# A change to a kernel

A Trainium2 kernel in Tile. Each change is traced through the code before it is run; then its result is given, and at the end why.

## The inputs

From the reference program:

~~~python
kernel_name = 'mk_gnn_resnorm_d1_gnn_r8_b42399'
_drawn_inputs = setup_inputs
def setup_inputs(seed: int=0):
    np.random.seed(seed)
    _w = jnp.asarray
    def _rec_inputs():
        import jax
        import jax.numpy as jnp
        _gk = jax.random.key(seed)
        x = -0.000202 + 1 * jax.random.normal(jax.random.fold_in(_gk, 1), (12500, 128), jnp.float32)
        _s = jax.random.randint(jax.random.fold_in(_gk, 2), (200000,), 0, 12500, jnp.int32)
        _d = jax.random.randint(jax.random.fold_in(_gk, 3), (200000,), 0, 12500, jnp.int32)
        _loop = jnp.arange(12500, dtype=jnp.int32)
        src = jnp.concatenate([_s, _d, _loop])
        dst = jnp.concatenate([_d, _s, _loop])
        _o = jnp.argsort(dst, stable=True)
        src = src[_o]
        dst = dst[_o]
        return (x, src, dst)
    x, src, dst = _rec_inputs()
    def _L0_gnn_setup():
        import jax, jax.numpy as jnp
        import numpy as np
        N_NODES = 6250
        N_EDGES = 100000
        IN_FEAT = 128
        OUT_FEAT = 128
        key = jax.random.key(seed)
        ks = jax.random.split(key, 9)
        s = 1.0 / np.sqrt(IN_FEAT)
        return {'x': jax.random.normal(ks[0], (N_NODES, IN_FEAT), dtype=jnp.float32), 'src': jax.random.randint(ks[1], (N_EDGES,), 0, N_NODES), 'dst': jax.random.randint(ks[2], (N_EDGES,), 0, N_NODES), 'W1': jax.random.uniform(ks[3], (IN_FEAT, OUT_FEAT), jnp.float32, -s, s), 'b1': jax.random.uniform(ks[4], (OUT_FEAT,), jnp.float32, -s, s), 'W2': jax.random.uniform(ks[5], (OUT_FEAT, 1), jnp.float32, -s, s), 'b2': jax.random.uniform(ks[6], (1,), jnp.float32, -s, s), 'W4': jax.random.uniform(ks[7], (IN_FEAT, OUT_FEAT), jnp.float32, -s, s), 'b4': jax.random.uniform(ks[8], (OUT_FEAT,), jnp.float32, -s, s)}
    _L0_gnn_all = _L0_gnn_setup()
    _L0_gnn_in = {k: v for k, v in _L0_gnn_all.items() if k in ('W1', 'b1', 'W2', 'b2', 'W4', 'b4')}
    del _L0_gnn_all
    return {'x': x, 'src': src, 'dst': dst, 'L0_gnn_W1': _L0_gnn_in['W1'], 'L0_gnn_b1': _L0_gnn_in['b1'], 'L0_gnn_W2': _L0_gnn_in['W2'], 'L0_gnn_b2': _L0_gnn_in['b2'], 'L0_gnn_W4': _L0_gnn_in['W4'], 'L0_gnn_b4': _L0_gnn_in['b4']}
def setup_inputs(seed=0):
    import zlib
    import numpy as np
    out = dict(_drawn_inputs(seed))
    spreads = {}
    factors = {'L0_gnn_b1': 26.638}
    for name, (base, spread) in spreads.items():
        noise = np.random.default_rng([zlib.crc32(name.encode()), seed]).standard_normal(out[name].shape)
        drawn = base * np.exp(spread * noise) if base else spread * noise
        out[name] = jnp.asarray(drawn.astype(out[name].dtype))
    for name, factor in factors.items():
        out[name] = (out[name] * factor).astype(out[name].dtype)
    return out
~~~

## The kernel

This version passes the check below. Parts that the changes do not touch are left out, as marked.

~~~python
from contextlib import ExitStack, contextmanager
import concourse.bass as bass
import concourse.tile as tile
from concourse import mybir
from concourse.bass import IndirectOffsetOnAxis, ds
from concourse.masks import make_identity
from concourse._compat import with_exitstack
F32 = mybir.dt.float32
BF16 = mybir.dt.bfloat16
F16 = mybir.dt.float16
I32 = mybir.dt.int32
U16 = mybir.dt.uint16
AF = mybir.ActivationFunctionType
OP = mybir.AluOpType
AX = mybir.AxisListType
SP = mybir.EngineType.SP
IN_ORDER = {mybir.EngineType.PE, mybir.EngineType.DVE, mybir.EngineType.Activation}
P = 128
D = 128
K = 8
J = K // 2
# ... lines 22 to 35 stand in the diff
LB = 5
NH = 4
NX = NH // 2
FIRST = P // K
# ... lines 40 to 50 stand in the diff
LEADS = tuple(range(8))
OPENING = ((0,), (1, 7), (2, 6), (3, 5), (4,))
NU = 4
BP = J * P
RW = BP + HK
# ... lines 56 to 65 stand in the diff
BPL = BL // 2
# ... lines 67 to 75 stand in the diff
@with_exitstack
def gnn_resnorm(
    ctx: ExitStack,
# ... lines 79 to 84 left out
    W2: bass.AP,
# ... lines 86 to 89 left out
):
    nc = tc.nc
    N = x.shape[0]
    E = src.shape[0]
    E1 = PLAIN * BE
    NS = PLAIN - (E1 - E) // CE
    NF = PLAIN + (E - E1) // CE
    TAIL = E - E1 - (NF - PLAIN) * CE
    NK = NS // SUB
# ... lines 99 to 105 stand in the diff
    while n0 < N:
        t = max(1, (N - n0) // P)
        p_ = min(P, (N - n0) // t)
        chunks.append((n0, p_, t))
        n0 += p_ * t
    const = ctx.enter_context(tc.tile_pool(name="const", bufs=1))
    dram = ctx.enter_context(tc.tile_pool(name="dram", bufs=1, space=bass.MemoryType.DRAM))
    z = dram.tile([N, 2 * D], F32, name="z")
    ep = ctx.enter_context(tc.tile_pool(name="edges", bufs=1))
    pp = ctx.enter_context(tc.tile_pool(name="placed", bufs=2))
    sets = [(s0, min(S2, NS - s0), min(S2, NF - s0)) for s0 in range(PLAIN, NS, S2)]
    placed = {0: (const.tile([P, K, PLAIN], I32, name="src0"),
                  const.tile([P, K, PLAIN], BF16, name="rel0"), None)}
# ... lines 119 to 126 left out
    def load(i):
# ... lines 128 to 131 left out
        dp = ep.tile([P, 1], I32, name="dp")
# ... lines 133 to 144 left out
        with nc.allow_non_contiguous_dma(reason="each block's and each part's first dst"):
            for h in range(LISTS):
                at = slice(h * S2, h * S2 + n)
                nc.sync.dma_start(bb[at], bass.AP(
                    tensor=dst.tensor, offset=dst.offset + e0, ap=[[SUB * CE, n // SUB], [0, SUB], [1, 1]]))
                nc.sync.dma_start(dp[at], bass.AP(
                    tensor=dst.tensor, offset=dst.offset + e0, ap=[[CE, n], [1, 1]]))
        return es, ed, bb, dp
# ... lines 153 to 163 stand in the diff
    base_r = early(NS, I32)[0:1, :]
    x2_buf = [early(D) for _ in range(W0)]
    for t in x2_buf:
        nc.vector.memset(t, 0.0)
    def load_bases(c0, c1):
        e0, step = (c0 * BE, BE) if c0 < PLAIN else (E1, CE)
        with nc.allow_non_contiguous_dma(reason="each part's first dst"):
            nc.sync.dma_start(base_r[:, c0:c1], bass.AP(
                tensor=dst.tensor, offset=dst.offset + e0, ap=[[0, 1], [step, c1 - c0]]))
# ... lines 173 to 187 left out
    load_bases(PLAIN, NS)
    wni = const.tile([P, 2, D], F32, name="wni")
    wneg = wni[:, 0, :]
    ident = wni[:, 1, :]
    make_identity(nc, ident)
    rows = {}
    for name, v in (("w2_r", W2), ("b4_r", b4)):
        rows[name] = const.tile([P, D], F32, name=name)
        nc.sync.dma_start(
            rows[name], bass.AP(tensor=v.tensor, offset=v.offset, ap=[[0, P], [1, D]]))
# ... lines 198 to 203 stand in the diff
    ident_b = const.tile([P, P], BF16, name="ident_b")
    iota_row = const.tile([P, P], F32, name="iota_row")
    nc.gpsimd.iota(iota_row, pattern=[[1, P]], base=0, channel_multiplier=0,
                   allow_small_or_imprecise_dtypes=True)
    iota_p = const.tile([P, 1], F32, name="iota_p")
    nc.gpsimd.iota(iota_p, pattern=[[0, 1]], base=0, channel_multiplier=1,
                   allow_small_or_imprecise_dtypes=True)
    lag = const.tile([P, P], F32, name="lag")
# ... lines 212 to 223 left out
    for i, t in enumerate(terms):
        at = slice(i * HALF // 2, i * HALF // 2 + 1)
        nc.vector.tensor_copy(b4_t[at], t[at])
        nc.vector.memset(third[at], 1.0)
    eps_c = const.tile([P, 1], F32, name="eps_c")
    nc.vector.memset(eps_c, EPS)
    ones_r = const.tile([1, P], F32, name="ones_r")
    nc.vector.memset(ones_r, 1.0)
    cps = ctx.enter_context(tc.tile_pool(name="ps_c", bufs=1, space=bass.MemoryType.PSUM))
    fix = cps.tile([P, 512], F32, name="fix")
# ... lines 234 to 239 stand in the diff
    assert BE <= NO * RW
    y2_buf = [const.tile([P, D], F32, name=f"y2{i}") for i in range(2 * NY)]
    for i, t in enumerate(y2_buf):
        nc.vector.memset(t, 0.0)
        for h in range(SUB) if i < NY else (1,):
            nc.sync.dma_start(t[h * HALF + SW:h * HALF + SW + 1, :], b1.rearrange("(o d) -> o d", o=1))
    away = const.tile([P, 1], F32, name="away")
    mine = const.tile([P, 1], F32, name="mine")
    less = const.tile([P, 1], F32, name="less")
    shy = const.tile([P, PLAIN // SUB], F32, name="shy")
# ... lines 250 to 254 left out
    def constants():
# ... lines 256 to 262 left out
        nc.vector.tensor_scalar(mine, half, float(SW), None, op0=OP.is_lt)
# ... lines 264 to 269 left out
        nc.vector.tensor_scalar(node_c, iota_p, float(HT), None, op0=OP.mult)
# ... lines 271 to 276 left out
        nc.vector.tensor_scalar(area_c, iota_row[:, :HR], -float(AREA), float(HR * AREA),
                                op0=OP.mult, op1=OP.add)
        return nodes, (apart, most, area_c)
    wxh_all = const.tile([P, 2 * SUB * HQ, AW], F32, name="wxh")
    wxh_buf = [wxh_all[:, i * SUB * HQ:(i + 1) * SUB * HQ, :] for i in range(2)]
    xT_all = const.tile([P, HX, HK], F32, name="xT")
    xT_flat = xT_all.rearrange("p j e -> p (j e)")
    xT_buf = [xT_flat[:, i * G * P:(i + 1) * G * P].rearrange("p (g e) -> p g e", e=P)
              for i in range(2)]
    wxe_buf = [xT_flat[:, 2 * G * P + i * K * AW:2 * G * P + (i + 1) * K * AW]
               .rearrange("p (k d) -> p k d", d=AW) for i in range(2)]
# ... lines 288 to 294 stand in the diff
    def pairs(s):
        return J if s < NF else JT
    def slots(s):
# ... lines 298 to 314 left out
    def gather(s):
        (src_i, _, _), i = set_of(s)
        for k in slots(s):
# ... lines 318 to 322 left out
            if s < NH and 0 <= at < len(table_steps):
                waits.append((table_steps[at], mybir.DependencyClass.Sync))
            if k == 0 and s in paced:
                waits.append((paced[s], mybir.DependencyClass.Sync))
# ... lines 327 to 330 left out
            gathers.append(ins)
    base_b = const.tile([1, NK], I32, name="base_b")
    base_f = early(NS)[0:1, :]
    first_c = xT_flat[:, late_at:late_at + NS]
    base_c = xT_flat[:, late_at + NS:late_at + 2 * NS].rearrange("p (b h) -> p b h", h=SUB)
    base_cs = base_c.rearrange("p b h -> p (b h)")
# ... lines 337 to 343 stand in the diff
        b0, b1_ = c0 // SUB, c1 // SUB
        nc.vector.tensor_scalar(base_b[:, b0:b1_], base_r[:, c0:c1:SUB], float(N - WB), None,
                                op0=OP.min)
        nc.vector.tensor_scalar(first_b[:, c0:c1], base_r[:, c0:c1], float(N - SW), None,
                                op0=OP.min)
        nc.vector.tensor_copy(base_f[:, c0:c1], base_r[:, c0:c1])
        pb = ps.tile([P, 2 * P * G], F32, name="px")[:, :c1 - c0]
        nc.tensor.matmul(pb, ones_r, base_f[:, c0:c1], start=True, stop=True)
        first = first_c[:, c0:c1]
# ... lines 353 to 383 left out
        pt = ps.tile([P, 2 * P * G], F32, name="px")[:, :n]
# ... lines 385 to 388 left out
    def place_first_dst(s0, m, ps, t):
# ... lines 390 to 397 left out
        nc.scalar.activation(placed[0][1][:, :, s0:s0 + m], r, AF.Copy)
        check(r, WB)
        check(o, SW)
    def place(i, scratch, es, ed, bb, dp):
        s0, n, full = sets[i]
        rows = [slice(0, P)] if full == S2 else [slice(h * S2, h * S2 + full) for h in range(LISTS)]
        lists = [slice(h * S2, h * S2 + n) for h in range(LISTS)]
        apart, most, area_c = hot_c
        v = nc.vector
# ... lines 407 to 413 stand in the diff
        v.tensor_sub(c[:, 2:3], dp, c[:, 2:3])
# ... lines 415 to 421 stand in the diff
                                   op0=OP.add, op1=OP.add)
        yield "s"
        t = ep.tile([P, WL], F32, name="et")
        nc.scalar.activation(t[:, :HL], ed[:, :HL], AF.Identity, scale=float(BIG), bias=c[:, 0:1])
        left = ep.tile([P, WL], F32, name="ew")
        nc.scalar.activation(left[:, :HL], ed[:, :HL], AF.Identity, scale=float(STEP), bias=c[:, 17:18])
        v.memset(left[:, HL:], 0.0)
        loop = float((NOT - 1) * BIG)
        v.tensor_scalar(t[:, HL:], t[:, HL - 1:HL], -loop, None, op0=OP.add)
        v.tensor_scalar(es[:, HL:], ed[:, HL - 1:HL], float(N - 1), None, op0=OP.min)
        C = -(-HL // 2)
# ... lines 433 to 478 left out
        free = ep.tile([P, WL], F32, name="ew")
        hs = free.bitcast(I32)[:, :2 * HKL].rearrange("p (a m) -> p a m", m=HKL)
        low, high = hs[:, 0, :], hs[:, 1, :]
        v.tensor_tensor(
            high.rearrange("p (r e) -> p r e", e=HE), tops,
            area_c.rearrange("p (r o) -> p r o", o=1).to_broadcast([P, HR, HE]), op=OP.subtract)
        hi = free.bitcast(F16)[:, -HKL:]
        hd = ep.tile([P, P * G], F32, name="eq").bitcast(BF16)
        near, far = hd[:, :HK].rearrange("p (l m) -> p l m", l=LISTS), hd[:, HK:HK + HKL]
        v.tensor_scalar(low, high, HOT - 1, None, op0=OP.bitwise_and)
        v.tensor_copy(hi, low)
        v.tensor_scalar(high, high, HOT.bit_length(), (1 << 13) - 1,
                        op0=OP.logical_shift_right, op1=OP.bitwise_and)
# ... lines 492 to 500 stand in the diff
        for q in range(HQ):
            nc.tensor.matmul(pt[:, q, :], hd[:, q * P:(q + 1) * P], ident_b, start=True, stop=True)
        yield "c"
        for q in range(HQ):
            for h in range(LISTS):
                a, e = max(h * HKL - q * P, 0), min((h + 1) * HKL - q * P, P)
                if a < e:
                    nc.scalar.activation(hrel[a:e, :, q], pt[a:e, q, h * S2:(h + 1) * S2], AF.Copy)
        hot_s = dram.tile([HR // RG, S2, LISTS, RG * HE], F16, name=f"hot_s{i}")
        rows_d = dram.tile([S2, RW], BF16, name=f"off_d{i}")
        for h, at in enumerate(lists):
            nc.sync.dma_start(hot_s[:, :n, h, :].rearrange("g p e -> p g e"),
                              hi[at].rearrange("p (g e) -> p g e", e=RG * HE))
            nc.sync.dma_start(
                rows_d[:n, BP:].rearrange("p (l m) -> p l m", l=LISTS)[:, h, :], far[at])
        hots[s0] = hot_s, hrel, n
        yield "s"
# ... lines 518 to 529 stand in the diff
            v.tensor_scalar(mark, mark, -1.0, 1.0, op0=OP.mult, op1=OP.add)
            if j:
                v.tensor_copy(odd[:, :1], c[:, 5:6])
            else:
                v.memset(odd[:, :1], 0.0)
            v.tensor_tensor_scan(odd[:, 1:], mark, keep, c[:, 5:6] if j else 0.0,
                                 op0=OP.mult, op1=OP.add)
            v.tensor_copy(c[:, 5:6], odd[:, m:])
            v.scalar_tensor_tensor(mark, mark, 0.0, odd[:, :m], op0=OP.is_equal, op1=OP.mult,
                                   accum_out=c[:, 6 + j:7 + j])
            v.tensor_add(keep, keep, mark)
            v.scalar_tensor_tensor(w[:, at], t[:, at], float((2 * NOT - 1) * BIG), keep,
                                   op0=OP.min, op1=OP.mult)
            v.tensor_scalar(out_, keep, -1.0, 1.0, op0=OP.mult, op1=OP.add)
            v.tensor_tensor_scan(count, out_, most.to_broadcast([P, m]),
# ... lines 545 to 554 stand in the diff
        v.tensor_add(c[:, 16:17], c[:, 16:17], c[:, 4:5])
        v.tensor_add(c[:, 16:17], c[:, 16:17], c[:, 15:16])
        for r in rows:
            v.tensor_scalar(b[r, 1:2], c[r, 4:5], -1.0, float(WL - BL), op0=OP.mult, op1=OP.add)
# ... lines 559 to 572 stand in the diff
                        op0=OP.logical_shift_right, op1=OP.bitwise_and)
        to = to.rearrange("p (e h) -> p e h", h=2)
        off = ep.tile([P, P * G], F32, name="eq").bitcast(BF16)[:, :BPL]
        nc.scalar.activation(off, to[:, :, 0], AF.Identity, bias=c[:, 1:2])
        for h, at in enumerate(lists):
            nc.sync.dma_start(rows_d[:n, h * BPL:(h + 1) * BPL], off[at])
        yield "k"
        t = ep.tile([P, WL], F32, name="ew")
        nc.scalar.activation(t[:, :BPL], to[:, :, 0], AF.Identity, bias=c[:, 2:3])
        v.tensor_scalar(t[:, BPL:BL], to[:, :, 1], float(NOT), None, op0=OP.is_ge)
# ... lines 583 to 590 left out
        for e, to in ((ends, src_i), (t[:, :BL].rearrange("p (h e) -> p h e", h=2), rel)):
# ... lines 592 to 596 left out
            to = to.rearrange("p (h l k) s -> p h l k s", h=2, l=LISTS)
# ... lines 598 to 603 left out
    with tc.manual_schedule(engines={SP}), tc.tile_pool(name="work", bufs=2) as wp, tc.tile_pool(
        name="ps_y", bufs=2, space=bass.MemoryType.PSUM
    ) as ps_y, tc.tile_pool(
        name="ps_l", bufs=1, space=bass.MemoryType.PSUM
    ) as ps_l:
        parts, blocks = {}, {}
        carry = [None]
        batch = []
        ready = []
        xTs = []
# ... lines 614 to 619 stand in the diff
            turn_y[0] += 1
            if turn_y[0] % 3 == 0:
                return pz.rearrange("p (g d) -> p g d", d=D)
            return ps_y.tile([P, G, D], F32, name="y")
        def wide():
            return ps_l.tile([P, 2 * P * G], F32, name="px")
        def turning():
# ... lines 627 to 633 stand in the diff
                g = at.stop - g0
                for j in range(g0, at.stop):
                    pe = nc.tensor.transpose(px[:, j, :np_], xt[:np_, j, :], ident[:np_, :np_])
                table_steps.append(pe)
                xT = next_xT()
                nc.scalar.activation(xT[:, :g, :np_], px[:, at, :np_], AF.Copy)
                py = y_tile()[:np_, :g]
                for j in range(g):
                    pe = nc.tensor.matmul(py[:, j, :], xT[:, j, :np_], wts[:, 0, :],
# ... lines 643 to 650 left out
        def after(instructions):
            with ExitStack() as stack:
                for i in instructions:
                    stack.enter_context(tc.issue_after(i.ins))
                yield
        def load_block(b):
            base = nc.values_load(base_b[0:1, b:b + 1], engines=[SP], min_val=0, max_val=N - WB,
                                  skip_runtime_bounds_check_because="base_b is at most N - WB")
            xw = wp.tile([P, D], F32, name="xw", bufs=5)
            nc.sync.dma_start(xw[:WB], x[ds(base, WB), :])
# ... lines 661 to 666 stand in the diff
                    first_b[0:1, b * SUB + h:b * SUB + h + 1], engines=[SP], min_val=0, max_val=N - SW,
                    skip_runtime_bounds_check_because="first_b is at most N - SW")
                rows = z[ds(first, SW), :D] if b >= W0 else x[ds(first, SW), :]
                to = y2b if h and b * SUB >= PLAIN else x2
                nc.sync.dma_start(to[h * HALF:h * HALF + SW, :], rows)
            if b * SUB >= PLAIN:
                (_, _, rows_d), i = set_of(b * SUB)
                to_all = wp.tile([P, RW], BF16, name="to_all")
# ... lines 675 to 685 left out
        def window(b):
            d = blocks[b]
            pw = turning()
# ... lines 689 to 694 left out
            pw = turning()
# ... lines 696 to 703 left out
        def load_dst(b):
            for h in range(SUB):
                nc.sync.dma_start(
                    ring(b)[h * HALF:(h + 1) * HALF].bitcast(I32),
                    bass.AP(tensor=dst.tensor, offset=dst.offset + (b * SUB + h) * BE,
                            ap=[[0, HALF], [1, BE]]))
        def plain_one_hots(b):
            oh = ring(b)
            for h in range(SUB):
# ... lines 713 to 732 stand in the diff
            for k0 in range(0, K if s < PLAIN else J, J):
                if s < NH:
                    spread_x(s, k0, copy_x(turn_x(s, k0)))
                    continue
                y = y_tile() if s < PLAIN - 1 else ps_y.tile([P, G, D], F32, name="y")
                d["y"].append(y)
                for j in range(J if s < PLAIN else pairs(s)):
                    nc.tensor.matmul(y[:, j, :], d["oh"][:, (k0 + j) * P:(k0 + j + 1) * P],
                                     y_of(s), start=True, stop=True)
        def turn_x(s, k0):
            px = turning().rearrange("p (k e) -> p k e", e=P)
# ... lines 744 to 746 left out
        def copy_x(px):
            xT = next_xT()
# ... lines 749 to 755 left out
                nc.tensor.matmul(y[:, j, :], d["oh"][:, (k0 + j) * P:(k0 + j + 1) * P],
                                 y_of(s), start=True, stop=False)
# ... lines 758 to 768 left out
        def logits(s):
            zs = rows_of(s)
            lg = parts[s]["lg"] = wp.tile([P, K, 1], F32, name="lg")
# ... lines 772 to 804 left out
        def gate_sums(s):
            wx = wx_of(s)
# ... lines 807 to 811 left out
        def weigh(s):
            zs = rows_of(s)
            if s < PLAIN:
                wx = wx_of(s)
# ... lines 816 to 820 left out
            wx = wx_of(s)[:, :, :D]
            if s < NF:
                xs = zs[:, :KV, D:]
                w, wx = w[:, :KV], wx[:, :KV]
            else:
                xs, w, wx = filled(zs[:, :, D:], s), filled(w, s), filled(wx, s)
            nc.vector.tensor_tensor(wx, xs, w.to_broadcast(list(xs.shape)), op=OP.mult)
        def weigh_rest(s):
            if s < NF:
                wx = wx_of(s)
                for k in range(KV, K):
                    nc.scalar.activation(wx[:, k, :D], rows_of(s)[:, k, D:], AF.Copy,
                                         scale=wx[:, k, D:D + 1])
# ... lines 834 to 836 left out
        newest = [None]
# ... lines 838 to 856 left out
        def hot_tiles(f, x=0):
# ... lines 858 to 860 left out
            for t in range(HT):
                nc.scalar.activation(of[:, t, :], hot_src[:, i % NU, :w], AF.Abs,
                                     bias=nodes[:, t:t + 1])
            nc.scalar.activation(of, of, AF.Relu, scale=-1.0, bias=1.0)
        def hot_products(f, x=0, pd=None):
# ... lines 866 to 872 left out
            to = pd.rearrange("p (m r e) -> p r m e", r=RG, e=HE)
# ... lines 874 to 878 left out
        def hot_out(f, pd):
            i0, g, i1, i = f
            pd = pd.rearrange("p (m l e) -> p m l e", l=LISTS, e=RG * HE)
            to = xT_all.rearrange("p j (l m) -> p j l m", l=LISTS)
            x = g * RG * HE
            a = i0
            while a < i1:
                j = (a - PLAIN) % HX
                m = min(i1 - a, HX - j)
                nc.scalar.activation(to[:, j:j + m, :, x:x + RG * HE], pd[:, a - i0:a - i0 + m], AF.Copy)
                a += m
        def tables():
            for r in range(0, HR, RG):
# ... lines 892 to 931 stand in the diff
            nc.vector.tensor_tensor(
                d["owh"], iota_f.to_broadcast([P, n, WB]),
                hrel[:, j:j + SUB, :].rearrange("p j (q o) -> p (j q) o", o=1).to_broadcast([P, n, WB]),
                op=OP.is_equal)
        def shift(b):
            sh = blocks[b]["sh"] = wp.tile([P, WB], F32, name="sh")
# ... lines 938 to 958 left out
        def add_up(s, halves=(0, 1)):
# ... lines 960 to 964 left out
            wx = wx_of(s)
# ... lines 966 to 971 left out
        def terms_of(s):
            wx = wx_of(s).rearrange("p (h k) d -> p k h d", h=2)
# ... lines 974 to 1007 left out
        def root():
            for sd, mv, of in rooted:
                m = len(of)
                nc.vector.reciprocal(sd[:WB, :m], sd[:WB, :m])
                ready.extend((base, vb[:WB], mv[:WB, j, 0:1], sd[:WB, j:j + 1])
                             for j, (base, vb) in enumerate(of))
            rooted.clear()
        def normalize(b):
            root()
            d = blocks.pop(b)
# ... lines 1018 to 1024 stand in the diff
            nc.vector.scalar_tensor_tensor(
                v[:WB], d["u"], d["deg"], mine, op0=OP.mult, op1=OP.add)
            st = wp.tile([P, nc.vector.BN_STATS_DIM], F32, name="st")
            nc.vector.bn_stats(st[:WB], v[:WB])
            nc.vector.bn_aggr(mv[:WB, i, :], st[:WB])
            of.append((d["base"], v))
# ... lines 1031 to 1037 stand in the diff
            if left < 3:
                root()
            for _ in range(min(1 if left >= 12 else 3, len(ready))):
                base, vb, mean, rstd = ready.pop(0)
                o = wp.tile([P, D], F32, name="o", bufs=2)
                nc.vector.tensor_scalar(o[:WB], vb, mean, rstd, op0=OP.subtract, op1=OP.mult)
                nc.sync.dma_start(out[ds(base, WB), :], o[:WB])
            assert left or not ready
        def fetch(b):
            if b < NK:
# ... lines 1048 to 1070 left out
        where = [lambda: ps_l.tile([P, P * G], F32, name="pa")]
        steps = [place(0, lambda: where[0](), *loaded), "k"]
        def advance(kinds, n=1):
            for _ in range(n):
                if steps[0] is None or steps[1] not in kinds:
                    return
                steps[1] = next(steps[0], None)
                if steps[1] is None:
                    steps[0] = None
# ... lines 1080 to 1082 left out
        rest_of = fetches[len(LEADS):]
        tiled = []
        def tiles_of(group):
            x = 0
            for f in group:
                hot_tiles(f, x)
                tiled.append((f, x))
                x += (f[2] - f[0]) * EP
        def products_of_tiles():
            bank = None
            for f, x in tiled:
                bank, pd = hot_products(f, x, bank)
                opened.append((f, pd))
# ... lines 1096 to 1102 stand in the diff
        def spend(kinds, most=NS):
            while most and credit[0] > 0 and steps[0] is not None and steps[1] in kinds:
                credit[0] -= cost[steps[1]]
                advance(kinds)
                most -= 1
        def early_part(s):
            b, h = divmod(s, SUB)
            if s == 8:
                tables()
            credit[0] = min(credit[0] + 5.5, 5.5) if s < PLAIN - 5 else 200.0
            if s == PLAIN - 4:
                credit[0] = 200.0
# ... lines 1115 to 1121 stand in the diff
                    fetch(b + 2)
                if NY <= b + 1 < W0:
                    window(b + 1)
            elif b and b + 3 < PLAIN // SUB:
# ... lines 1126 to 1131 stand in the diff
            spend("c")
            logits(s)
            ends.append(newest[0])
# ... lines 1135 to 1138 left out
            if s + 1 < NH:
                parts[s + 1]["y"] = []
                spread_x(s + 1, 0, copied.pop())
                xT = copy_x(turn_x(s + 1, J))
# ... lines 1143 to 1145 left out
                if s + 2 < NH:
                    px = turn_x(s + 2, 0)
# ... lines 1148 to 1151 left out
            if tiled:
                products_of_tiles()
            advance("p")
            gate_sums(s)
# ... lines 1156 to 1163 stand in the diff
                normalize(b - 2)
            spend("ksmz")
            if h == 0 and b + 1 < PLAIN // SUB:
                plain_one_hots(b + 1)
# ... lines 1168 to 1175 stand in the diff
            groups.append(fetches[i:i + len(group)])
            for f in groups[-1]:
                last = next((j for j, of in enumerate(groups) if any(e[3] == f[3] - NU for e in of)), -1)
                firsts.setdefault(PLAIN - 9 + last + 1, []).append(f)
# ... lines 1180 to 1199 left out
        where[0] = wide
        with after(done[9]):
            for b in range(NY):
# ... lines 1203 to 1206 left out
        with tc.manual_schedule(engines=IN_ORDER):
            for s in range(PLAIN):
                early_part(s)
# ... lines 1210 to 1215 stand in the diff
                if PLAIN + AHEAD <= s + 3 < NS:
                    paced[s + 3] = newest[0]
# ... lines 1218 to 1224 stand in the diff
                i, loaded = edges.pop(s)
# ... lines 1226 to 1284 stand in the diff
                part(s)
    bad_i = const.tile([P, 1], I32, name="bad_i")
    with tc.tile_pool(name="post_ps", bufs=1, space=bass.MemoryType.PSUM) as pps:
        one = const.tile([P, 1], F32, name="one")
        nc.vector.tensor_reduce(one, bad, AX.X, OP.max)
        pb = pps.tile([P, P], F32, name="pb2")
        nc.tensor.transpose(pb, one.to_broadcast([P, P]), ident)
# ... lines 1292 to 1296 left out
def any_dst(tc, x, out, src, dst, wneg, wts, b1, W2, b2_c, b4, b4_r, ident, iota_row, iota_p, eps_c):
    nc = tc.nc
    N = x.shape[0]
    E = src.shape[0]
    NT = -(-N // P)
    NF = N // P
    NR = (NT + 1) * P
# ... lines 1304 to 1306 left out
    with tc.tile_pool(name="g_dram", bufs=1, space=bass.MemoryType.DRAM) as dram:
        z = dram.tile([NR, 2 * D], F32, name="z")
        acc = dram.tile([NR, AW], F32, name="acc")
        with tc.tile_pool(name="g_pre", bufs=1) as ep:
            ZW = 3 * AW
# ... lines 1312 to 1314 left out
            for c in range(0, NR // P * AW, ZW):
                c1 = min(c + ZW, NR // P * AW)
# ... lines 1317 to 1320 left out
        with tc.tile_pool(name="g_tab", bufs=2) as tp, tc.tile_pool(
            name="g_tab_ps", bufs=2, space=bass.MemoryType.PSUM
        ) as tps:
            for t0, nt, n in groups:
# ... lines 1325 to 1331 left out
                for j in range(nt):
                    px = tps.tile([P, P], F32, name="gpx")
                    nc.tensor.transpose(px[:, :n], xs[:n, j, :], ident[:n, :n])
                    xT = tp.tile([P, P], F32, name="gxT")
# ... lines 1336 to 1340 left out
        with tc.tile_pool(name="gen1", bufs=1) as g1, tc.tile_pool(
            name="gen", bufs=2
        ) as gp, tc.tile_pool(name="gen_ps", bufs=2, space=bass.MemoryType.PSUM) as gps:
# ... lines 1344 to 1348 left out
            w2_r = g1.tile([P, D], F32, name="w2_r")
# ... lines 1350 to 1352 left out
            def block(e0, n_k, n_p):
# ... lines 1354 to 1362 left out
                for k, n in enumerate([n_p] * n_k):
# ... lines 1364 to 1373 left out
                    lg = gp.tile([P, 1], F32, name="glg")
# ... lines 1375 to 1393 left out
                    nc.vector.scalar_tensor_tensor(
                        e[:n, :n], same[:n, :n], 1.0, lower[:n, :n], op0=OP.mult, op1=OP.mult,
                        accum_out=c[:n, 0:1])
# ... lines 1397 to 1399 left out
                    to = gp.tile([P, 1], I32, name="gto")
# ... lines 1401 to 1411 left out
        with tc.tile_pool(name="g_fin", bufs=2) as fp, tc.tile_pool(
            name="g_fin_ps", bufs=2, space=bass.MemoryType.PSUM
        ) as fps:
            for t0, nt, n in groups:
                for j in range(nt):
# ... lines 1417 to 1421 left out
                    px = fps.tile([P, P], F32, name="fpx")
                    nc.tensor.transpose(px[:, :n], xs[:n], ident[:n, :n])
                    xT = fp.tile([P, P], F32, name="fxT")
# ... lines 1425 to 1438 left out
                    mv = fp.tile([P, 2], F32, name="fmv")
                    nc.vector.bn_aggr(mv[:n], st[:n])
                    sd = fp.tile([P, 1], F32, name="fsd")
# ... lines 1442 to 1448 left out
def kernel(**inputs):
# ... lines 1450 to 1454 left out
    for name in _INS:
        a = _np.ascontiguousarray(inputs[name])
        arrays[f"in_{name}_dram"] = a
        args.append(nc.dram_tensor(f"in_{name}_dram", a.shape, mybir.dt.from_np(a.dtype), kind="ExternalInput").ap())
    shape = tuple(inputs['x'].shape)
    args.append(nc.dram_tensor("out_0_dram", shape, F32, kind="ExternalOutput").ap())
# ... lines 1461 to 1464 left out
~~~

## The check

Each version is built for the chip and then run in the instruction-level simulator with its race detector on. The run must end, and the outputs must be finite and agree with the reference within bounds. A version can fail by a data race, a semaphore race, a deadlock, NaN or inf, wrong values, a read of memory that it has not written, or a refusal by the build. The simulator fills memory that was never written with NaN and refuses most reads of bytes that still belong to an earlier tile. Tile gives a tile its slot at its first write; tiles of one tag take their slots in the order in which the code first writes them, while other ready work may be reordered; a deadlock over slots is found when the kernel is built.

## Change 1, to the kernel above

~~~diff
--- before.py
+++ after.py
@@ -22,14 +22,15 @@
 KV = 4
 BE = K * P
 SUB = 2
-WB = 96
-SW = 48
+WB = 104
+SW = 56
+LW = 32
 HALF = 64
 AW = 130
 G = 4
 TC = 8
 TG = 7
-NZ = 7
+NZ = 6
 NW = 4
 EW = NW - 1
 AHEAD = 4
@@ -40,11 +41,11 @@
 MORE = 2
 PLAIN = FIRST + MORE
 HS = 16
-HR = 24
+HR = 32
 HT = 2
 HB = 8
-HX = HB + SUB
-RG = 3
+HX = HB + 1
+RG = 4
 HK = HR * HS
 HQ = HK // P
 HOT = P * HT
@@ -56,10 +57,9 @@
 NO = 2
 NY = 3
 W0 = 3
-LAST = 121
 LISTS = 2
 S2 = P // LISTS
-CE = 1402
+CE = 1532
 HL = CE // LISTS
 WL = HL + 1
 BL = BE // LISTS
@@ -67,9 +67,10 @@
 HE = HS // LISTS
 HKL = HR * HE
 PM = 53
-BIG = 1 << 16
+BIG = 1 << 14
 STEP = (PM + 1) * HOT
-AREA = SW * STEP
+AREA = LW * STEP
+MOVES = 9
 TAKEN = -float(1 << 26)
 NOT = P
 EPS = 1e-5
@@ -99,7 +100,8 @@
     JT = -(-TAIL // (2 * P))
     assert HOT == 256 and PM == 53 and (HR + 1) * AREA < 1 << 24 and CE % LISTS == 0
     assert N < BIG and HR * HOT <= N and len(LEADS) == HR // RG
-    assert HK % P == 0 and HX % SUB == 0 and PLAIN % SUB == 0 and SW < HALF and SUB * HALF == P
+    assert HK % P == 0 and PLAIN % SUB == 0 and SW < HALF and SUB * HALF == P
+    assert HK == P * G and 2 * AW + D + WB <= 512 and LW <= SW
     assert NS == NF + 1 and NS % SUB == 0 and TAIL <= BL and SUB == 2
     chunks = [(n0, P, TC) for n0 in range(0, N - P * TC + 1, P * TC)]
     n0 = len(chunks) * P * TC
@@ -153,11 +155,12 @@
     of_buf = const.tile([P, max(HT * RG * HB * HS, BE)], F32, name="of")
     tabs = const.tile([P, HR, HT, D], F32, name="tabs")
     tabs_flat = tabs.rearrange("p r t d -> p (r t d)")
+    spare_z = tabs_flat[:, HR * HT * D - 2 * K * D:].rearrange("p (k d) -> p k d", d=2 * D)
     used_of = [0]
     def early(n, dtype=F32):
         a = used_of[0]
         used_of[0] = a + -(-n // (2 if dtype == BF16 else 1))
-        assert used_of[0] <= HR * HT * D
+        assert used_of[0] <= HR * HT * D - 2 * K * D
         t = tabs_flat[:, a:used_of[0]]
         return t if dtype == F32 else t.bitcast(dtype)
     src_f = load_first(src, 0, FIRST)
@@ -198,6 +201,8 @@
     b4_r, w2_r = rows["b4_r"], rows["w2_r"]
     b2_c = const.tile([P, 1], F32, name="b2_c")
     nc.sync.dma_start(b2_c, bass.AP(tensor=b2.tensor, offset=b2.offset, ap=[[0, P], [1, 1]]))
+    w2_c = const.tile([P, 1], F32, name="w2_c")
+    nc.sync.dma_start(w2_c, W2)
     nc.sync.dma_start(wts[:, 1, :], W4)
     src_g = load_first(src, FIRST, MORE)
     dst_g = load_first(dst, FIRST, MORE)
@@ -234,6 +239,7 @@
     iota_f = fix[:, :WB].rearrange("p (o m) -> p o m", o=1)
     own_f = fix[:, WB:WB + D]
     w2_b = fix[:, WB + D:WB + 2 * D]
+    lgh = fix[:, 512 - 2 * K - SUB * HQ:512 - 2 * K].rearrange("p (i q) -> p i q", q=HQ)
     gate = fix[:, 512 - 2 * K:].rearrange("p (i k) -> p i k", k=K)
     w2_f = w2_r.rearrange("p (o m) -> p o m", o=1)
     oh_all = const.tile([P, NO * RW], F32, name="oh")
@@ -288,7 +294,7 @@
     for t in wxe_buf:
         nc.vector.memset(t[:, :, D + 1:], 1.0)
     late_at = 2 * G * P + 2 * K * AW
-    assert late_at + 2 * NS <= HX * HK
+    assert late_at + 2 * NS <= HX * HK and WB + 2 * D + 2 * K + SUB * HQ <= 512
     hot_src = const.tile([P, NU, RG * HB * HS], F16, name="hot_src")
     hots = {}
     zbuf = [const.tile([P, K, 2 * D], F32, name=f"zbuf{i}") for i in range(NZ)]
@@ -337,7 +343,7 @@
     first_b = const.tile([1, NS], I32, name="first_b")
     step_c = const.tile([P, NK], F32, name="step_c")
     nc.vector.memset(step_c[:, 0:1], 0.0)
-    NB = 12
+    NB = 13
     bad = const.tile([P, 12 + NB * len(sets)], F32, name="bad")
     nc.vector.memset(bad, 0.0)
     def bases(c0, c1, ps):
@@ -407,7 +413,7 @@
         c = ep.tile([P, 24], F32, name="col")
         d0, nxt = ed[:, 0:1], ed[:, HL:]
         v.tensor_scalar(c[:, 0:1], dp, -float(BIG), float(NOT * BIG), op0=OP.mult, op1=OP.add)
-        v.tensor_scalar(c[:, 17:18], dp, -float(STEP), float(HR * AREA), op0=OP.mult, op1=OP.add)
+        v.tensor_scalar(c[:, 17:18], d0, -float(STEP), float(HR * AREA), op0=OP.mult, op1=OP.add)
         v.tensor_scalar(c[:, 1:2], dp, -float(N - SW), 0.0, op0=OP.add, op1=OP.max)
         v.tensor_scalar(c[:, 1:2], c[:, 1:2], -float(NOT), None, op0=OP.add)
         v.tensor_scalar(c[:, 2:3], bb, float(N - WB), float(NOT), op0=OP.min, op1=OP.add)
@@ -415,7 +421,11 @@
         v.tensor_sub(c[:, 3:4], nxt, d0)
         v.tensor_sub(c[:, 18:19], nxt, dp)
         b = bad[:, 12 + NB * i:12 + NB * (i + 1)]
+        v.tensor_sub(c[:, 19:20], d0, dp)
+        for k in range(2):
+            v.tensor_add(c[:, 20 + k:21 + k], c[:, 1 + k:2 + k], c[:, 19:20])
         v.tensor_scalar(b[:, 0:1], c[:, 18:19], -float(SW - 1), None, op0=OP.add)
+        v.tensor_scalar(b[:, 12:13], c[:, 3:4], -float(LW - 1), None, op0=OP.add)
         v.tensor_scalar(b[:, 2:3], c[:, 2:3], -1.0, -float(NOT), op0=OP.mult, op1=OP.add)
         for r in rows:
             v.scalar_tensor_tensor(b[r, 3:4], c[r, 2:3], float(NOT - WB + 1), c[r, 18:19],
@@ -492,9 +502,9 @@
         v.tensor_scalar(high, high, float(-(-(1 << 16) // ((PM + 1) // 2))), None, op0=OP.mult)
         v.tensor_scalar(high, high, 16, None, op0=OP.logical_shift_right)
         v.tensor_scalar(low, high, float(SW), 0.0, op0=OP.is_ge, op1=OP.add, accum_out=c[:, 15:16])
-        v.tensor_scalar(far, high, c[:, 1:2], float(NOT), op0=OP.add, op1=OP.add)
+        v.tensor_scalar(far, high, c[:, 20:21], float(NOT), op0=OP.add, op1=OP.add)
         for h in range(LISTS):
-            v.tensor_scalar(near[:, h, :], high, c[:, 2:3], float(NOT), op0=OP.add, op1=OP.add)
+            v.tensor_scalar(near[:, h, :], high, c[:, 21:22], float(NOT), op0=OP.add, op1=OP.add)
         yield "p"
         hrel = pp.tile([P, S2, HQ], BF16, name="hrel")
         pt = scratch()[:, :HQ * P].rearrange("p (q j) -> p q j", q=HQ)
@@ -518,12 +528,12 @@
         w = ep.tile([P, WL], I32, name="ed")
         NC = 4
         C = -(-WL // NC)
-        assert 3 * C <= WL - HKL // 2 and 3 * C < 2 * P * G
+        assert 3 * C <= WL - HKL // 2 and 2 * HKL <= WL - HKL // 2 and 2 * C < 2 * P * G
         for j in range(NC):
             at = slice(j * C, min(j * C + C, WL))
             m = at.stop - at.start
             pw = scratch()[:, :2 * P * G]
-            odd, count, far_on = pw[:, :m + 1], pw[:, C + 1:C + 1 + m], pw[:, 2 * C + 1:2 * C + 1 + m]
+            odd, count = pw[:, :m + 1], pw[:, C + 1:C + 1 + m]
             keep, out_, mark = (free[:, k * C:k * C + m] for k in range(3))
             v.tensor_scalar(keep, t[:, at], float(NOT * BIG), None, op0=OP.is_ge)
             v.scalar_tensor_tensor(mark, t[:, at], float(BIG), keep, op0=OP.is_ge, op1=OP.add)
@@ -545,10 +555,8 @@
                                  c[:, 4:5] if j else 0.0, op0=OP.add, op1=OP.min)
             v.tensor_copy(c[:, 4:5], count[:, m - 1:])
             move = out_.bitcast(I32)
-            v.tensor_mul(far_on, count, keep)
-            v.tensor_scalar(keep, far_on, float(LAST), None, op0=OP.is_ge)
-            v.scalar_tensor_tensor(move, keep, -float(P + LAST), far_on, op0=OP.mult, op1=OP.add)
-            v.scalar_tensor_tensor(w[:, at], move, 24, w[:, at], op0=OP.logical_shift_left,
+            v.tensor_mul(move, count, keep)
+            v.scalar_tensor_tensor(w[:, at], move, 31 - MOVES, w[:, at], op0=OP.logical_shift_left,
                                    op1=OP.bitwise_or)
             yield "s" if j < NC - 1 else "m"
         v.tensor_reduce(c[:, 16:17], c[:, 6:6 + NC], AX.X, OP.add)
@@ -559,14 +567,14 @@
             v.tensor_sub(b[r, 10:11], c[r, 16:17], c[r, 3:4])
             v.tensor_scalar(b[r, 10:11], b[r, 10:11], -float(HKL + 1), None, op0=OP.add)
             v.tensor_scalar(b[r, 11:12], b[r, 10:11], -1.0, None, op0=OP.mult)
-        assert SW + HKL < 2 * LAST and LAST < P - 1 and WL <= 2 * P * G
-        for r, m in enumerate([1 << r for r in range(7)] + [LAST]):
-            u = ep.tile([P, WL], I32, name="et" if r % 2 else "ew")
+        assert SW + HKL < 1 << MOVES and BIG << 8 == 1 << (31 - MOVES) and MOVES % 2 and WL <= 2 * P * G
+        for r, m in enumerate([1 << r for r in range(MOVES)]):
+            u = ep.tile([P, WL], I32, name="ew" if r % 2 else "et")
             bit = scratch().bitcast(I32)[:, :WL]
-            v.tensor_scalar(bit, w, 7 - r, 31, op0=OP.logical_shift_left, op1=OP.arith_shift_right)
+            v.tensor_scalar(bit, w, MOVES - r, 31, op0=OP.logical_shift_left, op1=OP.arith_shift_right)
             v.scalar_tensor_tensor(u, bit, -1, w, op0=OP.bitwise_xor, op1=OP.bitwise_and)
             v.copy_predicated(u[:, :WL - m].bitcast(F32), bit[:, m:], w[:, m:].bitcast(F32))
-            yield "m" if r < 7 else "z"
+            yield "m" if r < MOVES - 1 else "z"
             w = u
         to = ep.tile([P, WL], I32, name="ed")[:, :BL]
         v.tensor_scalar(to, w[:, :BL], BIG.bit_length() - 1, 2 * NOT - 1,
@@ -614,6 +622,7 @@
         def next_xT():
             xTs.append(xT_buf[len(xTs) % len(xT_buf)])
             return xTs[-1]
+        staged = [*zbuf[NX:], spare_z]
         pz = ps_l.tile([P, P * G], F32, name="pz")
         turn_y = [0]
         def y_tile():
@@ -627,7 +636,7 @@
             return ps_l.tile([P, P * G], F32, name="pd")
         def table_chunk(c, xt):
             n0, np_, m = chunks[c]
-            zt = zbuf[NX + c % (NZ - NX)]
+            zt = staged[c % len(staged)]
             px = wide().rearrange("p (t e) -> p t e", e=P)
             for g0 in range(0, m, G):
                 at = slice(g0, min(g0 + G, m))
@@ -661,6 +670,8 @@
             blocks[b] = {"base": base, "xw": xw}
             y2 = blocks[b]["y2"] = y2_buf[b % NY]
             y2b = blocks[b]["y2b"] = y2_buf[NY + b % NY] if b * SUB >= PLAIN else y2
+            if PLAIN <= b * SUB < PLAIN + NY * SUB:
+                nc.vector.memset(y2[HALF:], 0.0)
             x2 = blocks[b]["x2"] = y2 if b >= W0 else x2_buf[b]
             for h in range(SUB):
                 first = nc.values_load(
@@ -713,20 +724,21 @@
                 parts[b * SUB + h] = {"oh": oh[h * HALF:(h + 1) * HALF]}
             nc.scalar.activation(oh, oh.bitcast(I32), AF.Abs, scale=mine, bias=shy[:, b:b + 1])
             nc.scalar.activation(oh, oh, AF.Relu, scale=-1.0, bias=1.0)
-        def one_hot(s):
-            b, h = divmod(s, SUB)
-            if h:
-                return
+        def one_hot(b, c0=0, c1=RW):
             at = (b - PLAIN // SUB) % NO * RW
             oh = oh_all[:, at:at + RW]
             blocks[b]["oh"] = oh
-            for i in range(SUB):
-                parts[s + i] = {"oh": oh[i * HALF:(i + 1) * HALF]}
-            nc.scalar.activation(oh, blocks[b]["to_all"], AF.Abs, scale=mine, bias=away)
+            if not c0:
+                for i in range(SUB):
+                    parts[b * SUB + i] = {"oh": oh}
+            oh = oh[:, c0:c1]
+            nc.scalar.activation(oh, blocks[b]["to_all"][:, c0:c1], AF.Abs, scale=mine, bias=away)
             nc.scalar.activation(oh, oh, AF.Relu, scale=-1.0, bias=1.0)
         def y_of(s):
             b, h = divmod(s, SUB)
-            return blocks[b]["y2b" if h else "y2"][h * HALF:(h + 1) * HALF, :]
+            if s >= PLAIN:
+                return blocks[b]["y2b" if h else "y2"]
+            return blocks[b]["y2"][h * HALF:(h + 1) * HALF, :]
         def spread_y(s):
             d = parts[s]
             d["y"] = []
@@ -892,40 +904,33 @@
                 nc.sync.dma_start(
                     tabs[:, r:r + RG], x[r * HOT:(r + RG) * HOT, :].rearrange(
                         "(r p t) d -> p r t d", p=P, t=HT))
-        def hot_px(b, q):
-            n = 2 * P * G // (2 * D)
-            t = (blocks[b]["px"] if q < n else pz).rearrange("p (q i d) -> p q i d", i=2, d=D)
-            return t[:, q % n]
-        def hot_rows(b):
-            s = b * SUB
-            blocks[b]["px"] = wide()
-            j = (s - PLAIN) % HX
-            xT = xT_all[:, j:j + SUB, :]
-            for h in range(SUB):
-                for q in range(HQ):
-                    to = hot_px(b, h * HQ + q)
-                    at = slice(q * P, (q + 1) * P)
-                    nc.tensor.matmul(to, xT[:, h, at], wni, start=True, stop=False)
-                    oh, y = parts[s + h]["oh"], y_of(s + h)
-                    if h:
-                        oh, y = blocks[b]["oh"], blocks[b]["y2b"]
-                    newest[0] = nc.tensor.matmul(to[:, 0, :], oh[:, BP + q * P:BP + (q + 1) * P], y,
-                                                 start=False, stop=True)
-        def hot_logits(b):
+        def hot_turned(t):
+            xT = xT_all[:, (t - PLAIN) % HX, :]
+            nc.tensor.matmul(pz, wneg, xT, start=True, stop=False)
+            nc.tensor.matmul(pz, y_of(t), blocks[t // SUB]["oh"][:, BP:], start=False, stop=True)
+        def hot_relu(t):
+            hr = parts[t]["hr"] = wp.tile([P, HK], F32, name="hr", bufs=1)
+            nc.scalar.activation(hr, pz, AF.Relu)
+        def hot_rows(t):
+            xT = xT_all[:, (t - PLAIN) % HX, :]
+            hr = parts[t]["hr"]
+            for q in range(HQ):
+                at = slice(q * P, (q + 1) * P)
+                nc.tensor.matmul(lgh[:, t % SUB, q:q + 1], hr[:, at], w2_c, start=True, stop=True)
+            for q in range(HQ):
+                at = slice(q * P, (q + 1) * P)
+                newest[0] = nc.tensor.transpose(pz[:, at], xT[:, at], ident)
+        def hot_weights(t):
+            b, h = divmod(t, SUB)
+            wx = wxh_buf[b % len(wxh_buf)][:, h * HQ:(h + 1) * HQ, :]
+            nc.scalar.activation(wx[:, :, D:D + 1], lgh[:, h].rearrange("p (q e) -> p q e", e=1),
+                                 AF.Sigmoid, bias=b2_c)
+            for q in range(HQ):
+                nc.scalar.activation(wx[:, q, :D], pz[:, q * P:(q + 1) * P], AF.Copy,
+                                     scale=wx[:, q, D:D + 1])
+        def one_hot_h(b):
             d = blocks[b]
-            lg = wp.tile([P, SUB * HQ, 1], F32, name="lgh")
-            for q in range(SUB * HQ):
-                h = wp.tile([P, D], F32, name="hh", bufs=1)
-                nc.vector.scalar_tensor_tensor(
-                    h, hot_px(b, q)[:, 0, :], 0.0, w2_r, op0=OP.max, op1=OP.mult,
-                    accum_out=lg[:, q, :])
-            wx = d["wxh"] = wxh_buf[b % len(wxh_buf)]
-            nc.scalar.activation(wx[:, :, D:D + 1], lg, AF.Sigmoid, bias=b2_c)
-        def hot_weights(b):
-            d = blocks[b]
-            wx = d["wxh"]
-            for q in range(SUB * HQ):
-                nc.scalar.activation(wx[:, q, :D], hot_px(b, q)[:, 1, :], AF.Copy, scale=wx[:, q, D:D + 1])
+            d["wxh"] = wxh_buf[b % len(wxh_buf)]
             (_, hrel, _), j = hot_set(b * SUB)
             n = SUB * HQ
             d["owh"] = wp.tile([P, n, WB], F32, name="owh")
@@ -1018,7 +1023,7 @@
             mine = d["own"]
             nc.vector.tensor_sub(mine, mine, d["a"][:WB, :D])
             if not batch:
-                batch.append((wp.tile([P, LB, 2], F32, name="mv"), []))
+                batch.append((wp.tile([P, LB, 2], F32, name="mv", bufs=3), []))
             mv, of = batch[0]
             i = len(of)
             v = wp.tile([P, D], F32, name="v", bufs=LB + 1)
@@ -1031,7 +1036,7 @@
             left = NK - 1 - b
             if len(of) == LB or left < 3:
                 m = len(of)
-                sd = wp.tile([P, LB], F32, name="sd")
+                sd = wp.tile([P, LB], F32, name="sd", bufs=3)
                 nc.scalar.activation(sd[:WB, :m], mv[:WB, :m, 1], AF.Sqrt, bias=eps_c[:WB])
                 rooted.append((sd, mv, of))
                 batch.clear()
@@ -1096,7 +1101,7 @@
             tiled.clear()
         def fetch_step(s):
             for f in rest_of:
-                if f[0] - 5 == s:
+                if f[0] - 4 == s:
                     tiles_of([f])
         credit = [0.0]
         cost = {"k": 0.85, "s": 3.5, "p": 3.5, "m": 2.5, "z": 0.0, "c": 0.0, None: 0.0}
@@ -1115,7 +1120,7 @@
                 spend("kspmcz")
                 assert steps[0] is None
                 credit[0] = 0.0
-            for f in firsts.get(s, []) + [f for f in rest_of if max(f[0] - 8, PLAIN - 5) == s]:
+            for f in firsts.get(s, []) + [f for f in rest_of if max(f[0] - 7, PLAIN - 4) == s]:
                 hot_load(f)
             if h == 0:
                 if b + 2 >= NY:
@@ -1126,6 +1131,9 @@
                 load_dst(b + 3)
             while opened:
                 hot_out(*opened.pop(0))
+            if s == PLAIN - 1:
+                hot_turned(PLAIN)
+                hot_relu(PLAIN)
             if h and b:
                 total(b - 1)
                 own(b - 1)
@@ -1156,8 +1164,10 @@
             weigh(s)
             if s + 2 < NH:
                 copied.append(copy_x(px))
-            if s + 2 >= PLAIN:
-                one_hot(PLAIN + 2 * h)
+            if s == PLAIN - 2:
+                one_hot(PLAIN // SUB)
+            if s == PLAIN - 1:
+                one_hot(PLAIN // SUB + 1, 0, BP)
             if h:
                 shift(b)
             if h == 0 and b > 1:
@@ -1168,8 +1178,9 @@
             if s - (PLAIN - 9) in range(len(OPENING)):
                 tiles_of(groups[s - (PLAIN - 9)])
             fetch_step(s)
-            if s == PLAIN - 2:
-                hot_rows(PLAIN // SUB)
+            if s == PLAIN - 1:
+                hot_rows(PLAIN)
+                hot_weights(PLAIN)
         ends = []
         groups, firsts, i = [], {}, 0
         for at, group in enumerate(OPENING, PLAIN - 9):
@@ -1210,6 +1221,8 @@
         for t in (wx_buf[EW], *wxh_buf):
             nc.vector.memset(t[:, :, D + 1:], 1.0)
         add_up(PLAIN - 1)
+        px = wide()
+        where[0] = lambda: px
         def spread_ahead(s):
             if s + 2 < NS:
                 spread_y(s + 2)
@@ -1218,7 +1231,8 @@
                     gather(s + 3)
         def part(s):
             b, h = divmod(s, SUB)
-            credit[0] = min(credit[0] + 2.1, 5.0)
+            t = s + 1
+            credit[0] = min(credit[0] + 2.5, 5.0)
             if s in turns:
                 edges[s + 3] = turns[s], load(turns[s])
             if s in edges:
@@ -1226,59 +1240,57 @@
                 assert steps[0] is None
                 steps[:] = place(i, lambda: where[0](), *loaded), "k"
             for f in rest_of:
-                if f[0] - 8 == s:
+                if f[0] - 7 == s:
                     hot_load(f)
             if h == 0:
                 fetch(b + 2)
             if s == PLAIN:
                 normalize(b - 2)
             done_b = h == 1 and PLAIN // SUB - 1 <= b - 1 < NK
+            if t < NS:
+                hot_turned(t)
             while opened:
                 hot_out(*opened.pop(0))
-            if h == 1:
-                advance("c")
+            if t < NS:
+                hot_relu(t)
             if done_b:
                 total(b - 1)
+            advance("c")
             if s < NS:
                 logits(s)
             if done_b:
                 finish(b - 1)
             spread_ahead(s)
+            if tiled:
+                products_of_tiles()
+            if t < NS:
+                hot_rows(t)
             if h == 0 and PLAIN // SUB <= b - 1 < NK:
                 add_block(b - 1)
-            if tiled:
-                products_of_tiles()
-            if h == 1 and b + 1 < NK:
-                hot_rows(b + 1)
             if h == 1 and b < NK:
                 begin_block(b)
+            if h == 0 and b + 1 < NK:
+                one_hot(b + 1, BP, RW)
+            if h == 1 and b + 2 < NK:
+                one_hot(b + 2, 0, BP)
+            if t < NS:
+                hot_weights(t)
             if s < NS:
                 open_gate(s)
-            if s < NS:
                 if h == 0:
-                    hot_logits(b)
+                    one_hot_h(b)
                 else:
                     shift(b)
+                    spend("kz", 1)
                 weigh(s)
-            if h == 1:
-                spend("kz", 1)
-            if h == 0 and b < NK:
-                hot_weights(b)
-            if s < NS:
                 gate_sums(s)
             if done_b:
                 own(b - 1)
             if s < NS:
                 weigh_rest(s)
-            if h == 1:
-                spend("kz")
-            elif b < NK:
-                where[0] = lambda: blocks[b]["px"]
-                spend("kspmz")
+            spend("kspmz")
             if done_b:
                 normalize(b - 1)
-            if h and s + 3 < NS:
-                one_hot(s + 3)
             fetch_step(s)
         with tc.manual_schedule(engines=IN_ORDER):
             for s in range(PLAIN, NS + 4):
~~~

### Trace

1. Hunks in order.
- Constants: WB 104, SW 56, LW 32, NZ 6, HR 32, HX 9, RG 4, CE 1532, BIG 1<<14, MOVES 9.
- Asserts follow the new constants. `spare_z` takes the last 2048 columns of `tabs`. New `w2_c` and `lgh` (8 columns of `fix`). NB becomes 13.
- `place`: areas start at `d0`; columns 19 to 21 of `c` are new; `far_on` goes; the moves get nine bits and the `et`/`ew` order flips.
- `table_chunk` uses `staged`. `load_block` clears `y2[HALF:]`. `one_hot` works in column ranges. `y_of` gives all 128 rows.
- The hot path becomes `hot_turned`, `hot_relu`, `hot_rows`, `hot_weights`, `one_hot_h`, per part, in `pz`, `hr`, `lgh` and `wxh`.
- `mv` and `sd` get 3 buffers. Fetch distances are 7 and 4. `part` is reordered and `px` becomes fixed scratch.

2. Do the sizes meet the asserts? E = 412500, PLAIN = 18, E1 = 18432, rest 394068 = 257*1532 + 344. So NF = 275, NS = 276, NK = 138, TAIL = 344 <= 512. 33*AREA = 33*442368 = 14598144 < 2^24. HK = 512 = P*G. 260+128+104 = 492. `late_at + 2*NS` = 3104+552 = 3656 <= 4608. `early` keeps its limit of 6144 columns. All hold.

3. Do the edges fit? A list has 766 edges; if all 256 hot slots fill, at most 510 of them are left, <= BL = 512. Mean degree is about 33: a list spans about 24 nodes (LW 32), a part about 47 (SW 56), a block about 94 (WB 104), with deviations near 1 to 2 nodes. The bounds are several deviations away.

4. Is the key exact? STEP = 13824 = 27*512, so `d0*STEP` and HR*AREA are multiples of 512 and exact in fp32. Decoding multiplies by 2428 and shifts by 16: for r up to 31, (27r+26)*2428 stays below (r+1)*65536. A value from a lower area is negative, and its masked field decodes far above SW. `c20 = c1 + d0 - dp` and `c21 = c2 + d0 - dp` turn a `d0` offset back into the old one. `c` has 24 columns and `b` now has 13. Correct.

5. Do nine move bits fit? `t` is at most 255*2^14, under 2^22. Moves are at most 56+256 = 312 < 512 and sit at bits 22 to 30; `MOVES - r` brings bit 22+r to bit 31. `tensor_mul(move, count, keep)` reads one PSUM and one SBUF input and writes int32 over `out_`, which the scan has already consumed. Scratch needs 193+192 = 385 columns. In `free`, three pieces end at 576 and `hi` starts at 639, so they are disjoint.

6. Does the flipped tag order put a live tile under a new one? r=0 writes `et`, where old `t` is finished; r=1 takes `ew` after `free`; r=8 ends in `et`. Then `to` takes `ed`, last read at r=0, and the later `t` takes `ew`. The current `w` in `et` is not displaced by the printed lines. No deadlock appears here.

7. Is every row of `y_of(t)` right when all 128 are contracted? `y2b` starts as zero with `b1` only at row 120, since `h` is only 1 there, and is loaded only at 64 to 119. `y2` has an upper half from the early blocks; the memset runs for b = 9, 10, 11, which are slots 0, 1, 2. Later loads send h=1 to `y2b`. The clear for 9 comes at s=14, after block 6; that for 11 at s=18, after block 8. Rows 57 to 63 stay zero. The opposite half of `oh` therefore meets zeros.

8. Are the one-hot halves written before use and kept long enough? s=16 writes block 9 whole; s=17 writes block 10 [0:512]; s=18 writes block 10 [512:1024]; s=19 writes block 11 [0:512]; s=20 its rest. `spread_y(20)` at s=18 and `hot_turned(20)` at s=19 find theirs. The last hot read of block 9 is `hot_turned(19)` at s=18, before s=20. `to_all(12)` at s=20 needs `to_all(10)`, last read at s=18. At the end, guards `b + 1 < NK` and `b + 2 < NK` match `t < NS`.

9. Does `HX = 9` suffice? Tiles run at f0-4, products at f0-3, `hot_out` at f0-2, first use at s = f0-1. `hot_out` writes at most HB = 8 columns, f0 to f0+7, between `hot_turned(f0-1)` and `hot_rows(f0-1)`. The one column left alone is that of f0-1, which the transpose still reads. The ring closes exactly. `hot_src` holds f0 = s+7 to s+4, four tiles, equal to NU.

10. Is the new algebra legal? `wneg` against `xT` and `y` against `oh[:, BP:]` both give [128, 512] in one bank, start then stop. `hr[:, at]` with `w2_c` gives [128,1] in `lgh`. `start=True` clears only bits in the `fix` bank, not `iota_f`, `own_f` or `w2_b`, by the Trainium skill's PSUM page. The same page's collision rule covers DVE reads of `fix` against PE writes; the shared tile makes Tile order them. `hr` with one buffer is read in `hot_rows(t)` before the next Relu.

11. Do `pz` contents survive? Order is turned, relu, transposes, weights in one part. `spread_y(17)` takes `ps_y`, and `logits(16)` comes before s=17. `px` is now touched in parts by `place` alone among printed lines, so a "c" result can wait a part.

12. Can `hot_weights(18)` at s=17 damage early data in `wxh`? The later memset of `wxh` touches only D+1 and precedes `add_up(17)`, which suggests the buffer is no longer borrowed then. `wxh` for b is read at s=2b+2 and rewritten from s=2b+3.

13. `spare_z` is overwritten by `tables()` at s=8; table chunks supply gathers before that, and both are views of one tile. `first_c` at columns 3104 on is now under opening column 6, written near s=11; the last reader of `first_c` is in left-out lines. With NZ = 6, the printed gather at s+3 needs four buffers; the early distance is left out. SBUF grows by roughly 13 KiB net; the total cannot be formed.

14. Weighing. No printed line leads to a fault. The riskiest new access is the 128-row `y_of`, closed by `nc.vector.memset(y2[HALF:], 0.0)` on slots 0 to 2. What remains is unseen: `first_c` under the ring, gather distance, and space. The forecast is a pass.

Verdict before the run: it passes the check (chance of passing: 74 in 100).

### Result

The version passed the check. It also gave the right result on a Trainium2 chip.

## Why change 1 passed

A near version deadlocked:

~~~text
DeadlockException: Deadlock detected!
Tile mv_31472 (needed by I-31477, InstBNStatsAggregate from kernel.py::1034) is waiting for a slot of tag 'mv' (without tag= or offset=, a tile's tag is its name) of pool 'work' (bufs=2); all of that tag's slots are held by mv_30384, mv_31377.
If the tiles on a line above must be live at the same time, raise bufs= for their tag or give some of them another tag.
  line 1473, in kernel: with tile.TileContext(nc) as tc:
~~~

From that version to this one:

~~~diff
--- before.py
+++ after.py
@@ -1024,5 +1024,5 @@
             nc.vector.tensor_sub(mine, mine, d["a"][:WB, :D])
             if not batch:
-                batch.append((wp.tile([P, LB, 2], F32, name="mv"), []))
+                batch.append((wp.tile([P, LB, 2], F32, name="mv", bufs=3), []))
             mv, of = batch[0]
             i = len(of)
@@ -1037,5 +1037,5 @@
             if len(of) == LB or left < 3:
                 m = len(of)
-                sd = wp.tile([P, LB], F32, name="sd")
+                sd = wp.tile([P, LB], F32, name="sd", bufs=3)
                 nc.scalar.activation(sd[:WB, :m], mv[:WB, :m, 1], AF.Sqrt, bias=eps_c[:WB])
                 rooted.append((sd, mv, of))
~~~

The easiest place to break is the tail of `normalize`. `CE = 1532` makes NK 138, so full batches of `LB = 5` end at block 134, and blocks 135, 136 and 137 (`left < 3`) each take their own `mv` and `sd`. At 135, `ready` gets five entries, then one, and three are popped: two of the full batch and one of 135 stay. The `bn_aggr` of 136 then needs a third `mv`, while the `tensor_scalar` reads that free the first stand later in the same DVE program, inside `manual_schedule(engines=IN_ORDER)`. `bufs=3` on `mv` supplies it. The three pops at 136 empty the two older tiles, so 137 finds a slot. `sd` lives alike and needs three by the same count.

The near version lacked only those two `bufs=3`. Its message names `mv`, needed by InstBNStatsAggregate, with both slots of `work` held; that this is block 136 is likely, since the message names no block. `sd` alone at two buffers: not run.

With `CE = 1402`, NK was 150. The last batches were 140 to 144, then 145 to 147, 148 and 149; pops at 145 and 146 emptied the older one, so two slots sufficed. The rule is the message's: all slots of the tag held by live tiles.

The trace in hindsight. No step reached the deciding risk; step 1 only notes that "`mv` and `sd` get 3 buffers". Step 14 is false in "What remains is unseen": the slot count of `mv` and `sd` is in printed lines and was never counted. It names the 128-row `y_of` as riskiest, whereas the near version broke on `mv`. The recounted numbers of steps 2 to 5 and 7 to 9 hold, among them TAIL 344, NK 138, 385 scratch columns and the nine-column ring. Step 13 rested on left-out lines for `first_c`, the gather distance and space, and step 12 inferred part of its order; the build and simulator pass settle that these caused no failure there, and the chip run gave the right result.

To carry over. When a change of `CE` alters the number of blocks, replay the short batches at the end of `normalize` and count live `mv` and `sd` tiles before each first write, because the remainder of NK by `LB` decides how many slots the in-order queue needs.
